# A change to a kernel

A Trainium2 kernel in raw Bass. Each change is traced through the code before it is run; then its result is given, and at the end why.

## The inputs

From the reference program:

~~~python
kernel_name = 'mk_seq_postln_d1_jaxref_r8_4a6538'
_drawn_inputs = setup_inputs
def setup_inputs(seed: int=0):
    np.random.seed(seed)
    _w = jnp.asarray
    def _L0_attn_setup():
        import jax, jax.numpy as jnp
        import numpy as np
        D_MODEL = 128
        NUM_HEADS = 16
        HEAD_DIM = D_MODEL // NUM_HEADS
        MAX_SEQ_LEN = 256
        def _rope_tables(seq_len, head_dim):
            inv_freq = 1.0 / 10000.0 ** (jnp.arange(0, head_dim, 2, dtype=jnp.float32) / head_dim)
            pos = jnp.arange(seq_len, dtype=jnp.float32)
            freqs = jnp.einsum('i,j->ij', pos, inv_freq)
            return (jnp.cos(freqs), jnp.sin(freqs))
        def _apply_rope(x, cos_half, sin_half):
            x_even = x[..., ::2]
            x_odd = x[..., 1::2]
            rot_even = x_even * cos_half - x_odd * sin_half
            rot_odd = x_even * sin_half + x_odd * cos_half
            return jnp.stack([rot_even, rot_odd], axis=-1).reshape(x.shape)
        key = jax.random.key(seed)
        ks = jax.random.split(key, 9)
        B, S = (2, 256)
        glorot = lambda k: jax.random.normal(k, (D_MODEL, D_MODEL), dtype=jnp.float32) * (1.0 / np.sqrt(D_MODEL))
        return {'x': jax.random.normal(ks[0], (B, S, D_MODEL), dtype=jnp.float32), 'wq': glorot(ks[1]), 'bq': jnp.zeros((D_MODEL,), jnp.float32), 'wk': glorot(ks[2]), 'bk': jnp.zeros((D_MODEL,), jnp.float32), 'wv': glorot(ks[3]), 'bv': jnp.zeros((D_MODEL,), jnp.float32), 'wo': glorot(ks[4]), 'bo': jnp.zeros((D_MODEL,), jnp.float32)}
    _L0_attn_in = _L0_attn_setup()
    def _L0_ffn_setup():
        import jax, jax.numpy as jnp
        import numpy as np
        H = 128
        E = 8
        B, S = (4, 256)
        key = jax.random.key(seed)
        k1, k2, k3, k4 = jax.random.split(key, 4)
        x = jax.random.normal(k1, (B, S, H), dtype=jnp.float32)
        wg = jax.random.normal(k2, (H, E), dtype=jnp.float32) * 0.02
        W = jax.random.normal(k3, (E, H, H), dtype=jnp.float32) * 0.02
        b = jax.random.normal(k4, (E, H), dtype=jnp.float32) * 0.02
        return {'x': x, 'wg': wg, 'W': W, 'b': b}
    _L0_ffn_in = _L0_ffn_setup()
    _d = {'L0_attn_x': _L0_attn_in['x'], 'L0_attn_wq': _L0_attn_in['wq'], 'L0_attn_bq': _L0_attn_in['bq'], 'L0_attn_wk': _L0_attn_in['wk'], 'L0_attn_bk': _L0_attn_in['bk'], 'L0_attn_wv': _L0_attn_in['wv'], 'L0_attn_bv': _L0_attn_in['bv'], 'L0_attn_wo': _L0_attn_in['wo'], 'L0_attn_bo': _L0_attn_in['bo'], 'L0_ffn_wg': _L0_ffn_in['wg'], 'L0_ffn_W': _L0_ffn_in['W'], 'L0_ffn_b': _L0_ffn_in['b']}
    _x0 = _d['L0_attn_x']
    _d['L0_attn_x'] = jax.random.normal(jax.random.fold_in(jax.random.key(seed), 1), (16, 256, 128), dtype=_x0.dtype)
    del _x0
    return _d
def setup_inputs(seed=0):
    import zlib
    import numpy as np
    out = dict(_drawn_inputs(seed))
    spreads = {'L0_attn_bq': (0.0, 0.456),
     'L0_attn_bk': (0.0, 0.573),
     'L0_attn_bv': (0.0, 0.1),
     'L0_attn_bo': (0.0, 0.1)}
    factors = {'L0_ffn_b': 8.0}
    for name, (base, spread) in spreads.items():
        noise = np.random.default_rng([zlib.crc32(name.encode()), seed]).standard_normal(out[name].shape)
        drawn = base * np.exp(spread * noise) if base else spread * noise
        out[name] = jnp.asarray(drawn.astype(out[name].dtype))
    for name, factor in factors.items():
        out[name] = (out[name] * factor).astype(out[name].dtype)
    return out
~~~

## The kernel

This version passes the check below. Parts that the changes do not touch are left out, as marked.

~~~python
import numpy as np
import concourse.bass as bass
from concourse import mybir
from contextlib import ExitStack
B, S, D = 16, 256, 128
H, HD = 16, 8
E = 8
TOK_TILES = S // 128
CAPACITY = B * S // E
GROUPS, GH = 4, 4
BLK = 32
NBLK = S // BLK
SCORE_ROWS = GH * 3 * HD
EPS = 1e-5
NEG = -3.0e9
BIG = float(2.0 ** 100)
SCALE = float(1.0 / np.sqrt(np.float32(HD)))
V_PITCH, V_ROW = 160, 640
V_WINDOW = [0, 96, 320, 416]
# ... lines 20 to 25 stand in the diff
    at = 0
    for name, w in (("ident", 128), ("before", 128), ("cos", S), ("sin", S), ("mask_a", BLK), ("mask_b", BLK),
                    ("stacked", BLK), ("head_cols", 128), ("head_is", GH), ("tie", E), ("max_sel", H)):
        CONSTS[name] = (at, w)
        at += w
    return at
NCONST = _layout()
def width(j):
    return S - BLK * j
# ... lines 35 to 41 left out
def columns_of(chunk):
    return sum(width(j) * len(gs) for j, gs in chunk)
def layer_kernel(nc, x, wq, bq, wk, bk, wv, bv, wo, bo, wg, W, b, const, expert_rows, out):
    f32, fr, bf = mybir.dt.float32, mybir.dt.float32r, mybir.dt.bfloat16
    ALU, ACT, AX = mybir.AluOpType, mybir.ActivationFunctionType, mybir.AxisListType
    x_t = x.rearrange("b (n p) d -> b p n d", p=128)
    out_t = out.rearrange("b (n p) d -> b p n d", p=128)
    shape = [B, GROUPS, GH, 3, HD, S]
    q_parts, k_parts = (nc.dram_tensor(f"{n}_parts", shape, f32, kind="Internal").ap() for n in "qk")
    q_turned, k_turned = (nc.dram_tensor(f"{n}_turned", shape, f32, kind="Internal").ap() for n in "qk")
    with ExitStack() as ctx:
        def sb(name, shape, dt=f32):
            return ctx.enter_context(nc.sbuf_tensor(name, shape, dt))
# ... lines 55 to 59 left out
        def C(name, rows=slice(0, 128)):
            at, w = CONSTS[name]
            return cst[rows, at:at + w]
        w_in = sb("w_in", [128, 5, 128])
        w_hi, w_lo = sb("w_hi", [128, 5, 128], fr), sb("w_lo", [128, 5, 128], fr)
# ... lines 65 to 85 stand in the diff
        x_in = sb("x_in", [128, 2, 128])
        xt_hi = [sb(f"xt_hi{p}", [128, S], fr) for p in range(2)]
        xt_lo = [sb(f"xt_lo{p}", [128, S], fr) for p in range(2)]
        rot = sb("rot", [128, 2, S])
        rot_hi, rot_lo = sb("rot_hi", [128, 2, S], fr), sb("rot_lo", [128, 2, S], fr)
        turn_hi, turn_lo = sb("turn_hi", [128, 2, S], fr), sb("turn_lo", [128, 2, S], fr)
        v_rows = sb("v_rows", [128, 2, 128])
        q_diag = [sb(f"q_diag{p}", [128, GROUPS, GH, S], fr) for p in range(2)]
# ... lines 94 to 112 stand in the diff
        chosen, chosen_f = sb("chosen", [128, 2, E], bf), sb("chosen_f", [128, 2, E])
        seen = sb("seen", [128, E], bf)
        kept, n_kept, gate_kept = sb("kept", [128, 2, E]), sb("n_kept", [128, 2]), sb("gate_kept", [128, 2])
        route = sb("route", [128, S], fr)
        ps_a = [pb(f"ps_a{i}", [128, 512]) for i in range(2)]
        ps_b = [pb(f"ps_b{i}", [128, 512]) for i in range(2)]
# ... lines 119 to 125 stand in the diff
            xt_ready qk_ready v_ready a_ready b_ready pv_ready y_ready x1t_ready logits_ready loc_ready
# ... lines 127 to 133 stand in the diff
        s_ = {n: sem(n) for n in names}
        def after(eng, name, t, per=1, k=0):
            n = t * per + k
            if isinstance(n, int):
                n = min(n, B * per)
                if n <= 0:
                    return
            eng.wait_ge(s_[name], n)
        def of_seq(v, t):
            return v[t] if isinstance(t, int) else v[bass.ds(t, 1)].squeeze(0)
        def diag_block(t, g, j):
            return t[:, g, :, :].rearrange("p h x -> p (h x)")[:, j:GH * S:NBLK]
        def has(t):
            return not isinstance(t, int) or 0 <= t < B
        block = ctx.enter_context(nc.Block())
        def all_steps(eng, step):
            for s in range(-1, 3):
                step(s, s % 2, lambda o: (s + o) // 2)
            with eng.Fori(0, (B - 4) // 2) as u:
                for k in range(2):
# ... lines 154 to 160 stand in the diff
            w = s_["w_loaded"]
            for i, a in ((0, wq), (2, wk), (4, wv)):
# ... lines 163 to 178 stand in the diff
                if has(a):
                    after(sp, "xt_ready", a)
                    sp.dma_start(x_in[:, :, :], of_seq(x_t, a)).then_inc(s_["x_loaded"], 16)
                if has(d):
                    after(sp, "xb_done", d)
                    sp.dma_start(x_res[:, :, :], of_seq(x_t, d)).then_inc(s_["res_loaded"], 16)
                if has(b):
                    after(sp, "pv_ready", b - 2, NCH, NCH)
                    kp, qp = of_seq(k_turned, b), of_seq(q_parts, b)
                    sp.dma_start(q_plain[p][0:SCORE_ROWS, :, :].bitcast(f32), qp.rearrange("g h t d x -> (h t d) g x"))\
                        .then_inc(s_[f"bops_loaded{p}"], 16)
                    for hl in range(GH):
                        sp.dma_start(k_diag[p][24 * hl:24 * hl + 24, :, hl, :].bitcast(f32),
                                     kp[:, hl].rearrange("g t d x -> (t d) g x")).then_inc(s_[f"bops_loaded{p}"], 16)
                if has(e):
                    after(sp, "out_done", e, 1, 1)
                    sp.dma_start(of_seq(out_t, e), y_out[:, :, :]).then_inc(s_["stored"], 16)
                if has(a):
                    for src, name, dsts in ((rot_hi, "rothi_done", ((0, q_parts, 0), (0, q_parts, 2), (1, k_parts, 0), (1, k_parts, 1))),
# ... lines 198 to 200 left out
                        after(sp, name, a, 1, 1)
                        for qk, dst, tau in dsts:
                            sp.dma_start(of_seq(dst, a)[:, :, tau].rearrange("g h d x -> (g h) d x"),
                                         src[:, qk, :].bitcast(f32)).then_inc(s_["parts_written"], 16)
                    after(sp, "parts_written", a, 192, 192)
                    qp, kp = of_seq(q_turned, a), of_seq(k_parts, a)
                    after(sp, "a_ready", a - 2, NCH, NCH)
                    sp.dma_start(k_plain[q][0:SCORE_ROWS, :, :].bitcast(f32), kp.rearrange("g h t d x -> (h t d) g x"))\
                        .then_inc(s_[f"aops_loaded{q}"], 16)
                    for hl in range(GH):
                        sp.dma_start(q_diag[q][24 * hl:24 * hl + 24, :, hl, :].bitcast(f32),
                                     qp[:, hl].rearrange("g t d x -> (t d) g x")).then_inc(s_[f"aops_loaded{q}"], 16)
                if has(b):
                    after(sp, "maxrows_done", b, 1, 1)
                    sp.dma_start(q_plain[p][SCORE_ROWS:128, :, :].bitcast(f32),
                                 max_rows[:, :].bitcast(f32).unsqueeze(1).broadcast_to([32, GROUPS, S]))\
                        .then_inc(s_["maxrows_loaded"], 16)
            all_steps(sp, step)
            after(sp, "out_done", B - 1, 1, 1)
            sp.dma_start(of_seq(out_t, B - 1), y_out[:, :, :]).then_inc(s_["stored"], 16)
            sp.wait_ge(s_["stored"], 16 * B)
        @block.gpsimd
        def _(pool):
            def inverse_deviation(mv, rs, n, d):
                after(pool, f"mv{n}_done", d, 2, 2)
                pool.nop(nofuse=True)
                pool.tensor_scalar(rs[:, :], mv[:, :, 1], EPS, None, ALU.add).then_inc(s_[f"ve{n}_done"], 1)
# ... lines 228 to 234 stand in the diff
                pool.memset(k_diag[p][:, :, :, :].bitcast(f32), 0.0)
                pool.memset(k_plain[p][:, :, :].bitcast(f32), 0.0)
                pool.memset(q_plain[p][:, :, :].bitcast(f32), 0.0).then_inc(s_["ready_pool"], 1)
            pool.memset(seen[:, :], 0.0).then_inc(s_["ready_pool"], 1)
            def step(s, p, half):
                a, b, c, d = s + 1, s, s - 1, s - 2
                if has(d):
                    after(pool, "res_loaded", d, 16, 16)
                    after(pool, "z1_done", d)
                    pool.tensor_tensor(x_bias[:, :, :], x_res[:, :, :],
                                       out_bias[:, :].unsqueeze(1).broadcast_to([128, 2, 128]), ALU.add)\
                        .then_inc(s_["xb_done"], 1)
                    inverse_deviation(mv1, rs1, 1, d)
                if has(a):
                    after(pool, "roped", a, 1, 1)
                    pool.tensor_tensor(rot[:, :, :], rot_c[:, :, :], rot_s[:, :, :], ALU.add).then_inc(s_["rot_done"], 1)
# ... lines 251 to 255 left out
                    pool.tensor_tensor(rot_lo[:, :, :], rot[:, :, :], rot_hi[:, :, :].bitcast(f32), ALU.subtract)\
                        .then_inc(s_["rotlo_done"], 1)
                if has(b):
                    after(pool, "vrows_done", b, 1, 1)
                    after(pool, "pv_ready", b - 2, NCH, NCH)
# ... lines 261 to 265 left out
                    for jj in range(4):
                        for hl in range(GH):
                            dst = v_diag[p][BLK * hl:BLK * hl + BLK, jj:NBLK:4, :].rearrange("p t (g c) -> p t g c", c=V_PITCH)
                            src = v_rows[BLK * jj:BLK * jj + BLK, :, :].rearrange("p t (g c) -> p t g c", g=GROUPS)
                            last = pool.tensor_copy(dst[:, :, :, HD * hl:HD * hl + HD], src[:, :, :, HD * hl:HD * hl + HD])
                    last.then_inc(s_["v_done"], 1)
                    after(pool, "v_done", b, 1, 1)
                if has(d):
                    after(pool, "loc_ready", d, 1, 1)
                    for t in range(TOK_TILES):
                        pool.tensor_tensor(seen[:, :], seen[:, :], chosen[:, t, :], ALU.add).then_inc(s_["seen_done"], 1)
# ... lines 277 to 281 left out
        def _(act):
            act.wait_ge(s_["c_loaded"], 16)
            act.wait_ge(s_["ready_pool"], 3)
            for p in range(2):
                for g in range(GROUPS):
                    last = act.activation(
                        k_diag[p][SCORE_ROWS:128, g, :, :],
                        C("max_sel", slice(SCORE_ROWS, 128))[:, GH * g:GH * g + GH].unsqueeze(2).broadcast_to([32, GH, S]),
                        ACT.Copy)
                last.then_inc(s_["ready_act"], 1)
            def step(s, p, half):
                a, b, c, d = s + 1, s, s - 1, s - 2
                q = 1 - p
                for slot in range(SLOTS):
                    k = slot - B_SLOT
                    if has(c) and 0 <= k < NCH:
                        n = columns_of(CHUNKS[k])
                        after(act, "b_ready", c, NCH, k + 1)
                        after(act, "pv_ready", c, NCH, k + 1 - PR)
                        act.activation(probs[:, k % PR, 0:n], ps_b[k % 2][:, 0:n], ACT.Exp, scale=SCALE)\
                            .then_inc(s_["exp_done"], 1)
                    if slot == 2 and has(a):
                        after(act, "xt_ready", a, 1, 1)
                        after(act, "v_ready", a - 2, 1, 1)
                        act.activation(xt_hi[q][:, :], ps_m[:, 1, 0:S], ACT.Copy).then_inc(s_["xh_done"], 1)
                    if slot == 6 and has(d):
                        after(act, "x1t_ready", d, 1, 1)
                        act.activation(x1t_hi[:, :], ps_n[:, 0:S], ACT.Copy).then_inc(s_["x1h_done"], 1)
                    if slot == 8 and has(b):
                        after(act, "v_ready", b, 1, 1)
                        after(act, "v_done", b)
                        act.activation(v_rows[:, :, :], ps_m[:, 0, 0:256].rearrange("p (t c) -> p t c", t=2), ACT.Copy)\
                            .then_inc(s_["vrows_done"], 1)
                    if slot in (7, 9) and has(a):
                        src, dst, n, m = (rot_hi, turn_hi, "rothi_done", "turnhi_done") if slot == 7 else \
# ... lines 317 to 319 left out
                        act.activation(dst[:, :, :].rearrange("p i (r j) -> p i j r", j=NBLK),
                                       src[:, :, :].bitcast(f32).rearrange("p i (j r) -> p i j r", j=NBLK), ACT.Copy)\
                            .then_inc(s_[m], 1)
                    if slot == 9 and has(d):
                        after(act, "below_done", d, 1, 1)
                        act.activation(e_gate[:, :, :], below[:, :, :], ACT.Exp).then_inc(s_["egate_done"], 1)
# ... lines 326 to 340 stand in the diff
            dve.wait_ge(s_["c_loaded"], 16)
            for p in range(2):
# ... lines 343 to 354 stand in the diff
                    dve.tensor_scalar(dst[:, :, 0], src[:, :, 1], -1.0, None, ALU.mult)
# ... lines 356 to 369 stand in the diff
            dve.tensor_copy(bias_cols[:, :], ps_n[:, 0:5]).then_inc(s_["w_dve"], 1)
            dve.wait_ge(s_["w_dve"], 3)
            dve.tensor_copy(bv_wide[:, :], bias_cols[:, 4:5].broadcast_to([128, 128])).then_inc(s_["w_dve"], 1)
            dve.wait_ge(s_["w_ps_ready"], 2)
            dve.tensor_copy(we_hi[:, :, :], ps_m[:, :, :].rearrange("p a (e f) -> p (a e) f", e=4)).then_inc(s_["w_dve"], 1)
            dve.wait_ge(s_["w_dve"], 5)
            dve.tensor_tensor(we_lo[:, :, :], ps_m[:, :, :].rearrange("p a (e f) -> p (a e) f", e=4),
                              we_hi[:, :, :].bitcast(f32), ALU.subtract)
            dve.wait_ge(s_["w_ps_ready"], 3)
            dve.tensor_copy(out_bias[:, :], ps_n[:, 0:128]).then_inc(s_["w_dve"], 1)
            def norm_stats(z, st, mv, n, d):
                for t in range(2):
                    dve.bn_stats(st[:, t, :], z[:, t, :]).then_inc(s_[f"st{n}_done"], 1)
                for t in range(2):
# ... lines 384 to 389 stand in the diff
                for t in range(2):
                    last = dve.tensor_scalar(y_out[:, t, :], z2[:, t, :], mv2[:, t, 0:1], rs2[:, t:t + 1],
                                             ALU.subtract, ALU.mult)
                last.then_inc(s_["out_done"], 1)
            def step(s, p, half):
                a, b, c, d, e = s + 1, s, s - 1, s - 2, s - 3
                q = 1 - p
                for slot in range(SLOTS):
                    k = slot - A_SLOT
                    if has(b) and 0 <= k < NCH:
                        after(dve, "a_ready", b, NCH, k + 1)
# ... lines 401 to 403 left out
                        for j, gs in CHUNKS[k]:
                            n = len(gs) * width(j)
                            last = dve.tensor_reduce(row_max[:, NBLK - 1 - j, gs[0]:gs[-1] + 1],
                                                     ps_a[k % 2][:, col:col + n].rearrange("p (g x) -> p g x", g=len(gs)),
# ... lines 408 to 413 stand in the diff
                        after(dve, "xh_done", a, 1, 1)
                        dve.tensor_tensor(xt_lo[q][:, :], ps_m[:, 1, 0:S], xt_hi[q][:, :].bitcast(f32), ALU.subtract)\
                            .then_inc(s_["xl_done"], 1)
                    if slot == 2 and has(d):
                        after(dve, "y_ready", d, 1, 1)
                        after(dve, "xb_done", d, 1, 1)
                        dve.tensor_tensor(z1[:, :, :], ps_m[:, 0, 0:2 * 128].rearrange("p (t f) -> p t f", t=2),
                                          x_bias[:, :, :], ALU.add).then_inc(s_["z1_done"], 1)
                        after(dve, "z1_done", d, 1, 1)
                        norm_stats(z1, st1, mv1, 1, d)
                    if slot == 3 and has(d):
                        after(dve, "rs1_done", d, 1, 1)
                        for t in range(2):
                            dve.tensor_scalar(x1[:, t, :], z1[:, t, :], mv1[:, t, 0:1], rs1[:, t:t + 1],
                                              ALU.subtract, ALU.mult).then_inc(s_["x1_done"], 1)
                    if slot == 4 and has(a):
                        after(dve, "qk_ready", a, 1, 1)
                        after(dve, "rot_done", a)
                        for i in range(2):
                            dve.scalar_tensor_tensor(out=rot_c[:, i, :], in0=ps_m[:, 0, S * i:S * i + S],
                                                     scalar=bias_cols[:, 2 * i:2 * i + 1], in1=C("cos"),
                                                     op0=ALU.add, op1=ALU.mult)
                            last = dve.scalar_tensor_tensor(out=rot_s[:, i, :], in0=ps_m[:, 1, S * i:S * i + S],
                                                            scalar=bias_cols[:, 2 * i + 1:2 * i + 2], in1=C("sin"),
                                                            op0=ALU.add, op1=ALU.mult)
                        last.then_inc(s_["roped"], 1)
                    if slot == 6 and has(d):
                        after(dve, "x1h_done", d, 1, 1)
                        dve.tensor_tensor(x1t_lo[:, :], ps_n[:, 0:S], x1t_hi[:, :].bitcast(f32), ALU.subtract)\
# ... lines 443 to 451 stand in the diff
                                                 in1=C("tie").unsqueeze(1).broadcast_to([128, 2, E]),
                                                 op0=ALU.is_ge, op1=ALU.mult).then_inc(s_["rank_done"], 1)
                        after(dve, "rank_done", d, 1, 1)
                        dve.tensor_reduce(first[:, :], rank[:, :, :], AX.X, ALU.max).then_inc(s_["first_done"], 1)
                        after(dve, "first_done", d, 1, 1)
                        after(dve, "seen_done", d, 2)
                        dve.tensor_tensor(chosen[:, :, :], rank[:, :, :], first[:, :].unsqueeze(2).broadcast_to([128, 2, E]),
                                          ALU.is_equal)
                        dve.tensor_tensor(chosen_f[:, :, :], rank[:, :, :], first[:, :].unsqueeze(2).broadcast_to([128, 2, E]),
                                          ALU.is_equal).then_inc(s_["chosen_done"], 1)
                    if slot == 10 and has(d):
                        after(dve, "egate_done", d, 1, 1)
                        dve.tensor_reduce(e_sum[:, :], e_gate[:, :, :], AX.X, ALU.add).then_inc(s_["gate_sum"], 1)
                        after(dve, "gate_sum", d, 1, 1)
                        dve.reciprocal(gate[:, :], e_sum[:, :]).then_inc(s_["gate_done"], 1)
                        after(dve, "loc_ready", d, 1, 1)
                        dve.tensor_scalar(route[0:E, :], ps_route, -1.0, BIG, ALU.add, ALU.mult)
                        dve.scalar_tensor_tensor(out=kept[:, :, :], in0=ps_loc, scalar=float(CAPACITY),
                                                 in1=chosen_f[:, :, :], op0=ALU.is_lt, op1=ALU.mult)\
                            .then_inc(s_["route_done"], 1)
                        after(dve, "route_done", d, 1, 1)
                        dve.tensor_reduce(n_kept[:, :], kept[:, :, :], AX.X, ALU.add).then_inc(s_["nkept_done"], 1)
                        after(dve, "nkept_done", d, 1, 1)
                        dve.tensor_tensor(gate_kept[:, :], n_kept[:, :], gate[:, :], ALU.mult).then_inc(s_["gk_done"], 1)
                    if slot == 11 and has(b):
                        after(dve, "a_taken", b, NCH, NCH)
                        dve.tensor_tensor(max_wide[:, :, :].rearrange("p i (g h) -> p (i g) h", g=GROUPS),
                                          row_max[:, :, :].rearrange("p i g -> p (i g)").unsqueeze(2).broadcast_to([128, NBLK * GROUPS, GH]),
                                          C("head_is").unsqueeze(1).broadcast_to([128, NBLK * GROUPS, GH]), ALU.mult)\
                            .then_inc(s_["widened"], 1)
                        after(dve, "widened", b, 1, 1)
                        dve.tensor_copy(max_parts[:, :, 0:H], max_wide[:, :, :]).then_inc(s_["parted"], 1)
# ... lines 484 to 497 stand in the diff
                        dve.tensor_reduce(y_sel[:, t, :], ps_m[:, :, :].rearrange("p a (e f) -> p f (a e)", e=4),
                                          AX.X, ALU.max).then_inc(s_["moe_taken"], 1)
                        after(dve, "moe_taken", d, 2, t + 1)
                        after(dve, "gk_done", d, 1, 1)
                        dve.scalar_tensor_tensor(out=z2[:, t, :], in0=y_sel[:, t, :], scalar=gate_kept[:, t:t + 1],
                                                 in1=x1[:, t, :], op0=ALU.mult, op1=ALU.add).then_inc(s_["z2_done"], 1)
# ... lines 504 to 509 left out
        def _(pe):
            pe.wait_ge(s_["w_dve"], 2)
            for i in range(5):
                mm = pe.matmul(ps_n[:, i:i + 1], bias_rows[0:1, i, :], one[0:1, 0:1], start=(i == 0), stop=True, skip_group_check=True)
            mm.then_inc(s_["w_ps_ready"], 1)
            for e in range(E):
# ... lines 516 to 527 stand in the diff
                pe.matmul(out, sh, ml, start=False, stop=False, skip_group_check=True)
                return pe.matmul(out, sl, mh, start=False, stop=stop, skip_group_check=True)
            def masks(dst, chunk, rows, at_end):
                col = 0
                for j, gs in chunk:
# ... lines 533 to 539 stand in the diff
            def step(s, p, half):
                a, b, c, d = s + 1, s, s - 1, s - 2
                q = 1 - p
                for slot in range(SLOTS):
                    k = slot - B_SLOT
                    if has(c) and 0 <= k < NCH:
                        if k == 0:
                            after(pe, f"bops_loaded{q}", half(-1), 80, 80)
                            after(pe, "maxrows_loaded", c, 16, 16)
                        after(pe, "exp_done", c, NCH, k - 1)
# ... lines 550 to 556 stand in the diff
                            after(pe, f"aops_loaded{p}", half(0), 80, 80)
                        after(pe, "a_taken", b, NCH, k - 1)
# ... lines 559 to 565 stand in the diff
                        if k == 0:
                            after(pe, "v_done", c, 1, 1)
                            after(pe, "normed", c, 2)
                        for j, g, col in parts_of(CHUNKS[k]):
                            mm = pe.matmul(ps_pv[:, g // 2, BLK * j:S], v_diag[q][:, j, V_WINDOW[g]:V_WINDOW[g] + 128],
                                           probs[:, k % PR, col:col + width(j)], start=(j == 0 and g == 0),
                                           stop=(k == NCH - 1), skip_group_check=True)
                        mm.then_inc(s_["pv_ready"], 1)
                    if slot == 2 and has(a):
                        after(pe, "x_loaded", a, 16, 16)
                        after(pe, "moe_taken", d - 1, 2, 2)
                        after(pe, "vrows_done", b - 1, 1, 1)
                        for t in range(2):
                            mm = pe.transpose(ps_m[:, 1, 128 * t:128 * t + 128], x_in[:, t, :], C("ident"))
                        mm.then_inc(s_["xt_ready"], 1)
                    if slot == 2 and has(d):
# ... lines 582 to 590 stand in the diff
                        if has(d):
                            after(pe, "z1_done", d, 1, 1)
                        for i in range(2):
                            for o in range(2):
                                mm = three(ps_m[:, o, S * i:S * i + S], (w_hi[:, 2 * i + o, :], w_lo[:, 2 * i + o, :]),
                                           (xt_hi[q][:, :], xt_lo[q][:, :]), i == 0, i == 1)
                        mm.then_inc(s_["qk_ready"], 1)
                    if slot == 5 and has(d):
                        after(pe, "x1_done", d, 2, 2)
                        after(pe, "maxrows_done", b)
                        for t in range(2):
                            mm = pe.transpose(ps_n[:, 128 * t:128 * t + 128], x1[:, t, :], C("ident"))
                        mm.then_inc(s_["x1t_ready"], 1)
                    if slot == 6 and has(b):
# ... lines 605 to 608 left out
                        for t in range(2):
                            tok = slice(128 * t, 128 * t + 128)
                            mm = three(ps_m[:, 0, tok], (xt_hi[p][:, tok], xt_lo[p][:, tok]),
                                       (w_hi[:, 4, :], w_lo[:, 4, :]), t == 0, t == 1)
                        mm.then_inc(s_["v_ready"], 1)
# ... lines 614 to 622 stand in the diff
                        after(pe, "seen_done", d, 2)
                        for t in range(2):
                            terms = [(before_bf, chosen[:, t, :]), (ones_bf, seen[:, :])] + [(ones_bf, chosen[:, 0, :])] * t
                            for i, (l, r) in enumerate(terms):
                                pe.matmul(ps_loc[:, t, :], l[:, :], r, start=(t == 0 and i == 0), stop=(i == len(terms) - 1),
                                          skip_group_check=True)
                        for t in range(2):
                            mm = pe.transpose(ps_route[:, 128 * t:128 * t + 128], chosen_f[:, t, :], C("ident"))
                        mm.then_inc(s_["loc_ready"], 1)
                    if slot == 12 and has(b):
# ... lines 633 to 640 stand in the diff
                        t = (slot - 11) // 2
                        if t == 0:
                            if has(b):
                                after(pe, "vrows_done", b, 1, 1)
                        else:
                            after(pe, "moe_taken", d, 2, 1)
                        for h in range(2):
                            o = ps_m[:, h, :].rearrange("p (e f) -> p e f", e=4)
                            tok = slice(128 * t, 128 * t + 128)
                            three(o, (x1t_hi[:, tok], x1t_lo[:, tok]), (we_hi[:, 4 * h:4 * h + 4, :], we_lo[:, 4 * h:4 * h + 4, :]),
# ... lines 651 to 653 left out
                            mm = pe.matmul(ps_m[:, h, :], route[:, tok], route_rows[:, 512 * h:512 * h + 512],
                                           start=False, stop=True, skip_group_check=True)
                        mm.then_inc(s_["moe_ready"], 1)
            all_steps(pe, step)
def constants():
    c = np.zeros((128, NCONST), np.float32)
    def put(name, v, rows=slice(0, 128)):
        at, w = CONSTS[name]
        c[rows, at:at + w] = v
    p = np.arange(128)
    put("ident", np.eye(128))
    put("before", (p[:, None] < p[None, :]))
    inv_freq = (np.float32(1) / np.float32(10000) ** (np.arange(0, HD, 2, dtype=np.float32) / np.float32(HD))).astype(np.float32)
    freqs = (np.arange(S, dtype=np.float32)[None, :] * inv_freq[:, None]).astype(np.float32)
    rows = (p % HD) // 2
    put("cos", np.cos(freqs[rows].astype(np.float64)))
    put("sin", np.sin(freqs[rows].astype(np.float64)))
    r, col = p % BLK, np.arange(BLK)
    put("mask_a", np.where(col[None, :] > r[:, None], NEG, 0.0))
    put("mask_b", np.where(col[None, :] < r[:, None], NEG, 0.0))
    put("stacked", r[:, None] == col[None, :])
    put("head_cols", (p[:, None] // BLK) == ((p[None, :] // HD) % GH))
    put("head_is", (p[:, None] // BLK) == np.arange(GH)[None, :])
    put("tie", (E - np.arange(E))[None, :])
    put("max_sel", -((np.arange(32)[:, None] % H) == np.arange(H)[None, :]).astype(np.float32), slice(SCORE_ROWS, 128))
    sel = np.repeat(np.eye(E, dtype=np.float32), 128, axis=1)
# ... lines 680 to 682 left out
def kernel(**inputs):
# ... lines 684 to 696 left out
    args.append(nc.dram_tensor("out_0_dram", (B, S, D), _mybir.dt.float32, kind="ExternalOutput").ap())
# ... lines 698 to 700 left out
~~~

## The check

Each version is built for the chip and then run in the instruction-level simulator with its race detector on. The run must end, and the outputs must be finite and agree with the reference within bounds. A version can fail by a data race, a semaphore race, a deadlock, NaN or inf, wrong values, a read of memory that it has not written, or a refusal by the build. The simulator fills memory that was never written with NaN and refuses most reads of bytes that still belong to an earlier tile. The race detector takes semaphore waits and drains, with what follows from them, as order. Queue order serves between TensorE's matmuls and transposes, except in the row-tile case below; on another engine it does not order a compute instruction's write after an earlier compute instruction's read, whatever the distance. It also counts as data races, when nothing orders them, two engines on one PSUM bank and 32-partition quadrant, reads included; two matmuls from different row tiles of one tiling mode into one bank and quadrant; and two Pool instructions in which different Q7 cores both read or both write the same 16 partitions, the cores being counted from each operand's start partition. A wait on an engine's compute instruction covers its earlier compute instructions. Most reads of SBUF or PSUM bytes last written under another tensor's name are refused, padding included.

## Change 1, to the kernel above

~~~diff
--- before.py
+++ after.py
@@ -20,6 +20,7 @@
 CHUNKS = [[(j, (2 * h, 2 * h + 1))] for j in range(4) for h in range(2)]
 CHUNKS += [[(4, (0, 1, 2, 3))], [(5, (0, 1, 2, 3)), (7, (0, 1, 2, 3))], [(6, (0, 1, 2, 3))]]
 NCH = len(CHUNKS)
+TILE_DONE = [1 + max(k for k, c in enumerate(CHUNKS) if any(j < n for j, _ in c)) for n in (NBLK // 2, NBLK)]
 A_SLOT, B_SLOT, PV_SLOT, SLOTS = 0, 2, 3, NCH + 3
 CONSTS = {}
 def _layout():
@@ -65,21 +66,20 @@
         bias_rows = sb("bias_rows", [1, 6, 128])
         bias_cols = sb("bias_cols", [128, 5])
         bv_wide = sb("bv_wide", [128, 128])
-        wo_plain = sb("wo_plain", [128, 128])
-        wo_rows = sb("wo_rows", [128, 2, 128])
+        wo_in = sb("wo_in", [128, 128])
         out_bias = sb("out_bias", [128, 128])
         PR = 3
         probs = sb("probs", [128, PR, 512])
         w_exp = probs[:, 0:2, :].rearrange("p a (e f) -> p (a e) f", f=128)
         we_hi, we_lo = sb("we_hi", [128, E, 128], fr), sb("we_lo", [128, E, 128], fr)
         wg_in = sb("wg_in", [128, E])
-        wg_hi, wg_lo = sb("wg_hi", [128, E], fr), sb("wg_lo", [128, E], fr)
+        wg_parts = sb("wg_parts", [128, 2, E], fr)
         rot_cs = sb("rot_cs", [128, 2, 2, S])
         rot_c, rot_s = rot_cs[:, 0], rot_cs[:, 1]
         rows_in = rot_cs[:, :, :, :].rearrange("p a b x -> p (a b x)")
         b_row = sb("b_row", [1, E * 128])
         route_rows = sb("route_rows", [128, E * 128], fr)
-        ident_r, mask_a_r, mask_b_r = sb("ident_r", [128, 128], fr), sb("mask_a_r", [128, BLK], fr), sb("mask_b_r", [128, BLK], fr)
+        ident_bf, mask_a_bf, mask_b_bf = sb("ident_bf", [128, 128], bf), sb("mask_a_bf", [128, BLK], bf), sb("mask_b_bf", [128, BLK], bf)
         stacked_r = sb("stacked_r", [128, BLK], fr)
         before_bf, ones_bf = sb("before_bf", [128, 128], bf), sb("ones_bf", [128, 128], bf)
         one, minus_half = sb("one", [1, 128]), sb("minus_half", [128, 2])
@@ -94,19 +94,20 @@
         k_plain = [sb(f"k_plain{p}", [128, GROUPS, S], fr) for p in range(2)]
         row_max = sb("row_max", [128, NBLK, GROUPS])
         max_wide = sb("max_wide", [128, NBLK, H])
-        max_parts = sb("max_parts", [128, NBLK, 128], fr)
+        max_parts = sb("max_parts", [128, NBLK, 2 * H], fr)
         max_rows = sb("max_rows", [32, S], fr)
         v_diag = [sb(f"v_diag{p}", [128, NBLK, V_ROW]) for p in range(2)]
         k_diag = [sb(f"k_diag{p}", [128, GROUPS, GH, S], fr) for p in range(2)]
         q_plain = [sb(f"q_plain{p}", [128, GROUPS, S], fr) for p in range(2)]
         inv_den = sb("inv_den", [128, 2, S])
-        attn = sb("attn", [128, 2, S])
+        attn = sb("attn", [128, S])
         x_res, x_bias = sb("x_res", [128, 2, 128]), sb("x_bias", [128, 2, 128])
         z1, x1, z2 = sb("z1", [128, 2, 128]), sb("x1", [128, 2, 128]), sb("z2", [128, 2, 128])
         y_sel, y_out = sb("y_sel", [128, 2, 128]), sb("y_out", [128, 2, 128])
         st1, mv1, rs1 = sb("st1", [128, 2, 6]), sb("mv1", [128, 2, 2]), sb("rs1", [128, 2])
         st2, mv2, rs2 = sb("st2", [128, 2, 6]), sb("mv2", [128, 2, 2]), sb("rs2", [128, 2])
         x1t_hi, x1t_lo = sb("x1t_hi", [128, S], fr), sb("x1t_lo", [128, S], fr)
+        logits = sb("logits", [128, 2, E])
         top, below, e_gate = sb("top", [128, 2]), sb("below", [128, 2, E]), sb("e_gate", [128, 2, E])
         e_sum, gate = sb("e_sum", [128, 2]), sb("gate", [128, 2])
         rank, first = sb("rank", [128, 2, E]), sb("first", [128, 2])
@@ -119,7 +120,7 @@
         ps_pv = pb("ps_pv", [128, 2, S])
         ps_m = pb("ps_m", [128, 2, 512])
         ps_n = pb("ps_n", [128, 512])
-        ps_log = ps_n[:, 0:2 * E].rearrange("p (t e) -> p t e", t=2)
+        ps_log = ps_n[:, 0:4 * E].rearrange("p (t w e) -> p t w e", t=2, w=2)
         ps_loc = ps_n[:, 32:32 + 2 * E].rearrange("p (t e) -> p t e", t=2)
         ps_route = ps_n[0:E, 64:64 + S]
         names = """w_loaded c_loaded x_loaded res_loaded parts_written aops_loaded0 aops_loaded1 bops_loaded0 bops_loaded1 maxrows_loaded stored
@@ -127,7 +128,7 @@
             ex_ready moe_ready w_ps_ready
             xh_done exp_done x1h_done egate_done maxrows_done
             a_taken xl_done roped v_done max_done widened parted den_done normed z1_done st1_done mv1_done rs1_done
-            x1_done x1l_done top_done below_done gate_sum gate_done rank_done first_done chosen_done kept_done nkept_done
+            x1_done x1l_done logits_done top_done below_done gate_sum gate_done rank_done first_done chosen_done kept_done nkept_done
             gk_done route_done moe_taken z2_done st2_done mv2_done rs2_done out_done
             ve1_done ve2_done turnhi_done turnlo_done vrows_done rot_done rothi_done rotlo_done xb_done chosenbf_done seen_done
             ready_dve ready_pool ready_act swapped split_hi w_dve""".split()
@@ -154,7 +155,7 @@
                     step(u * 2 + (3 + k), (3 + k) % 2, lambda o: u + (3 + k + o) // 2)
             for s in range(B - 1, B + 2):
                 step(s, s % 2, lambda o: (s + o) // 2)
-        N_WEIGHT_DMAS = 7 + 5 + 4 + 4
+        N_WEIGHT_DMAS = 12
         @block.sync
         def _(sp):
             sp.dma_start(cst[:, :], const).then_inc(s_["c_loaded"], 16)
@@ -163,16 +164,12 @@
                 sp.dma_start(w_in[:, i, :], a).then_inc(w, 16)
             for i, a in ((0, bq), (2, bk), (4, bv), (5, bo)):
                 sp.dma_start(bias_rows[:, i, :], a.rearrange("(o n) -> o n", o=1)).then_inc(w, 16)
-            sp.dma_start(wo_plain[:, :], wo).then_inc(w, 16)
+            sp.dma_start(wo_in[:, :], wo).then_inc(w, 16)
             sp.dma_start(wg_in[:, :], wg).then_inc(w, 16)
             sp.dma_start(w_exp[:, :, :], W.rearrange("e f h -> f e h")).then_inc(w, 16)
             sp.dma_start(b_row[:, :], b.rearrange("(o e) f -> o (e f)", o=1)).then_inc(w, 16)
             sp.wait_ge(s_["ready_pool"], 1)
             sp.dma_start(rows_in[0:E, :], expert_rows).then_inc(w, 16)
-            for gp in range(2):
-                for par in range(2):
-                    g = 2 * gp + par
-                    sp.dma_start(wo_rows[64 * par:64 * par + 32, gp, :], wo[32 * g:32 * g + 32, :]).then_inc(w, 16)
             def step(s, p, half):
                 a, b, c, d, e = s + 1, s, s - 1, s - 2, s - 3
                 q = 1 - p
@@ -228,7 +225,6 @@
                 after(pool, f"ve{n}_done", d, 1, 1)
                 pool.tensor_tensor(rs[:, :], rs[:, :], minus_half[:, :], ALU.pow).then_inc(s_[f"rs{n}_done"], 1)
             pool.memset(minus_half[:, :], -0.5)
-            pool.memset(wo_rows[:, :, :], 0.0)
             pool.memset(rows_in[:, :], 0.0).then_inc(s_["ready_pool"], 1)
             for p in range(2):
                 pool.memset(q_diag[p][:, :, :, :].bitcast(f32), 0.0)
@@ -326,15 +322,16 @@
                 if has(b):
                     after(act, "ex_ready", b, 1, 1)
                     after(act, "maxrows_loaded", b, 16)
-                    act.activation(max_rows[:, :], ps_n[0:32, 0:S], ACT.Copy).then_inc(s_["maxrows_done"], 1)
+                    for i in range(4):
+                        last = act.activation(max_rows[:, :].rearrange("m (i2 i r) -> m i i2 r", i2=2, i=4)[:, i],
+                                              ps_n[32 * i:32 * i + 32, 0:2 * BLK].rearrange("m (i2 r) -> m i2 r", i2=2), ACT.Copy)
+                    last.then_inc(s_["maxrows_done"], 1)
             all_steps(act, step)
         @block.vector
         def _(dve):
             dve.memset(one[:, :], 1.0)
             dve.memset(ones_bf[:, :], 1.0)
-            dve.memset(attn[:, :, :], 0.0)
             dve.memset(route[:, :].bitcast(f32), 1.0)
-            dve.memset(max_parts[:, :, :].bitcast(f32), 0.0)
             for p in range(2):
                 dve.memset(v_diag[p][:, :, :], 0.0).then_inc(s_["ready_dve"], 1)
             dve.wait_ge(s_["ready_dve"], 2)
@@ -343,12 +340,12 @@
                 for g in range(GROUPS):
                     dve.tensor_copy(v_diag[p][:, :, V_PITCH * g + 32:V_PITCH * g + 64],
                                     C("head_cols")[:, 0:32].unsqueeze(1).broadcast_to([128, NBLK, 32]))
-            dve.tensor_copy(ident_r[:, :], C("ident"))
-            dve.tensor_copy(mask_a_r[:, :], C("mask_a"))
-            dve.tensor_copy(mask_b_r[:, :], C("mask_b"))
+            dve.tensor_copy(ident_bf[:, :], C("ident"))
+            dve.tensor_copy(mask_a_bf[:, :], C("mask_a"))
+            dve.tensor_copy(mask_b_bf[:, :], C("mask_b"))
             dve.tensor_copy(stacked_r[:, :], C("stacked"))
             dve.tensor_copy(before_bf[:, :], C("before")).then_inc(s_["w_dve"], 1)
-            dve.wait_ge(s_["w_loaded"], 16 * 16)
+            dve.wait_ge(s_["w_loaded"], 16 * N_WEIGHT_DMAS)
             for i in (0, 2):
                 for t, rows in ((w_in, 128), (bias_rows, 1)):
                     src, dst = (t[0:rows, i + o, :].rearrange("p (m two) -> p m two", two=2) for o in (0, 1))
@@ -356,14 +353,14 @@
                     last = dve.tensor_copy(dst[:, :, 1], src[:, :, 0])
             last.then_inc(s_["swapped"], 1)
             dve.wait_ge(s_["swapped"], 1)
-            for hi, full in ((w_hi, w_in), (wg_hi, wg_in)):
-                dve.tensor_copy(hi.ap(), full.ap())
+            dve.tensor_copy(w_hi[:, :, :], w_in[:, :, :])
+            dve.tensor_copy(wg_parts[:, 0, :], wg_in[:, :])
             dve.tensor_copy(route_rows[:, :], rows_in[:, :]).then_inc(s_["split_hi"], 1)
             dve.wait_ge(s_["split_hi"], 1)
             dve.tensor_copy(route_rows[32:33, :], b_row[:, :]).then_inc(s_["split_hi"], 1)
             dve.wait_ge(s_["split_hi"], 2)
             dve.tensor_tensor(route_rows[64:65, :], b_row[:, :], route_rows[32:33, :].bitcast(f32), ALU.subtract)
-            dve.tensor_tensor(wg_lo[:, :], wg_in[:, :], wg_hi[:, :].bitcast(f32), ALU.subtract)
+            dve.tensor_tensor(wg_parts[:, 1, :], wg_in[:, :], wg_parts[:, 0, :].bitcast(f32), ALU.subtract)
             dve.tensor_tensor(w_lo[:, :, :], w_in[:, :, :], w_hi[:, :, :].bitcast(f32), ALU.subtract)\
                 .then_inc(s_["w_dve"], 1)
             dve.wait_ge(s_["w_ps_ready"], 1)
@@ -384,6 +381,18 @@
                     after(dve, f"st{n}_done", d, 2, t + 1)
                     dve.nop(nofuse=True)
                     dve.bn_aggr(mv[:, t, :], st[:, t, :]).then_inc(s_[f"mv{n}_done"], 1)
+            def normalise(c, t):
+                after(dve, "pv_ready", c, NCH, TILE_DONE[t])
+                if t == 0:
+                    after(dve, "y_ready", c)
+                tok = slice(128 * t, 128 * t + 128)
+                dve.reciprocal(inv_den[:, :, tok], ps_pv[:, :, tok]).then_inc(s_["den_done"], 1)
+                after(dve, "den_done", c, 2, t + 1)
+                for g in range(GROUPS):
+                    gp, at = g // 2, 64 * (g % 2)
+                    last = dve.tensor_tensor(attn[32 * g:32 * g + 32, tok], ps_pv[at:at + 32, gp, tok],
+                                             inv_den[at + 32:at + 64, gp, tok], ALU.mult)
+                last.then_inc(s_["normed"], 1)
             def output(e):
                 after(dve, "rs2_done", e, 1, 1)
                 after(dve, "stored", e, 16)
@@ -408,6 +417,8 @@
                                                      AX.X, ALU.max)
                             col += n
                         last.then_inc(s_["a_taken"], 1)
+                    if slot == 0 and has(d):
+                        normalise(d, 1)
                     if slot == 1 and has(e):
                         output(e)
                     if slot == 2 and has(a):
@@ -443,9 +454,12 @@
                             .then_inc(s_["x1l_done"], 1)
                     if slot == 8 and has(d):
                         after(dve, "logits_ready", d, 1, 1)
-                        dve.tensor_reduce(top[:, :], ps_log, AX.X, ALU.max).then_inc(s_["top_done"], 1)
+                        dve.tensor_reduce(logits[:, :, :], ps_log.rearrange("p t w e -> p t e w"), AX.X, ALU.add)\
+                            .then_inc(s_["logits_done"], 1)
+                        after(dve, "logits_done", d, 1, 1)
+                        dve.tensor_reduce(top[:, :], logits[:, :, :], AX.X, ALU.max).then_inc(s_["top_done"], 1)
                         after(dve, "top_done", d, 1, 1)
-                        dve.tensor_tensor(below[:, :, :], ps_log, top[:, :].unsqueeze(2).broadcast_to([128, 2, E]),
+                        dve.tensor_tensor(below[:, :, :], logits[:, :, :], top[:, :].unsqueeze(2).broadcast_to([128, 2, E]),
                                           ALU.subtract).then_inc(s_["below_done"], 1)
                         after(dve, "below_done", d, 1, 1)
                         dve.scalar_tensor_tensor(out=rank[:, :, :], in0=below[:, :, :], scalar=0.0,
@@ -484,14 +498,8 @@
                         after(dve, "parted", b, 2, 1)
                         dve.tensor_tensor(max_parts[:, :, H:2 * H], max_wide[:, :, :], max_parts[:, :, 0:H].bitcast(f32),
                                           ALU.subtract).then_inc(s_["parted"], 1)
-                    if slot == 13 and has(c):
-                        after(dve, "pv_ready", c, NCH, NCH)
-                        after(dve, "y_ready", c)
-                        dve.reciprocal(inv_den[:, :, :], ps_pv[:, :, :]).then_inc(s_["den_done"], 1)
-                        after(dve, "den_done", c, 1, 1)
-                        for par in range(2):
-                            dve.tensor_tensor(attn[64 * par:64 * par + 32, :, :], ps_pv[64 * par:64 * par + 32, :, :],
-                                              inv_den[64 * par + 32:64 * par + 64, :, :], ALU.mult).then_inc(s_["normed"], 1)
+                    if slot == 11 and has(c):
+                        normalise(c, 0)
                     if slot in (12, 13) and has(d):
                         t = slot - 12
                         after(dve, "moe_ready", d, 2, t + 1)
@@ -516,12 +524,12 @@
                 mm = pe.transpose(ps_m[:, e // 4, 128 * (e % 4):128 * (e % 4) + 128], w_exp[:, e, :], C("ident"))
             mm.then_inc(s_["w_ps_ready"], 1)
             pe.wait_ge(s_["w_dve"], 4)
-            pe.matmul(ps_n[:, 0:128], bv_wide[:, :], wo_plain[:, :], start=True, stop=False)
+            pe.matmul(ps_n[:, 0:128], bv_wide[:, :], wo_in[:, :], start=True, stop=False)
             pe.matmul(ps_n[:, 0:128], one[0:1, :], bias_rows[0:1, 5, :], start=False, stop=True).then_inc(s_["w_ps_ready"], 1)
             pe.wait_ge(s_["w_dve"], 6)
             pe.wait_ge(s_["ready_pool"], 4)
             pe.wait_ge(s_["ready_act"], 2)
-            pe.wait_ge(s_["w_loaded"], 16 * 16)
+            pe.wait_ge(s_["w_loaded"], 16 * N_WEIGHT_DMAS)
             def three(out, st, mv, start, stop):
                 (sh, sl), (mh, ml) = st, mv
                 pe.matmul(out, sh, mh, start=start, stop=False, skip_group_check=True)
@@ -533,7 +541,7 @@
                     n = len(gs) * width(j)
                     v = dst[:, col:col + n].rearrange("p (g x) -> p g x", g=len(gs))
                     v = v[:, :, width(j) - BLK:width(j)] if at_end else v[:, :, 0:BLK]
-                    mm = pe.matmul(v, ident_r[:, :], rows[:, :].unsqueeze(1).broadcast_to([128, len(gs), BLK]),
+                    mm = pe.matmul(v, ident_bf[:, :], rows[:, :].unsqueeze(1).broadcast_to([128, len(gs), BLK]),
                                    start=False, stop=True, skip_group_check=True)
                     col += n
                 return mm
@@ -550,7 +558,7 @@
                         for i, (j, g, col) in enumerate(parts_of(CHUNKS[k])):
                             pe.matmul(ps_b[k % 2][:, col:col + width(j)], diag_block(k_diag[q], g, j),
                                       q_plain[q][:, g, BLK * j:S], start=(i == 0), stop=False, skip_group_check=True)
-                        masks(ps_b[k % 2], CHUNKS[k], mask_b_r, False).then_inc(s_["b_ready"], 1)
+                        masks(ps_b[k % 2], CHUNKS[k], mask_b_bf, False).then_inc(s_["b_ready"], 1)
                     k = slot - A_SLOT
                     if has(b) and 0 <= k < NCH:
                         if k == 0:
@@ -559,7 +567,7 @@
                         for i, (j, g, col) in enumerate(parts_of(CHUNKS[k])):
                             pe.matmul(ps_a[k % 2][:, col:col + width(j)], diag_block(q_diag[p], g, NBLK - 1 - j),
                                       k_plain[p][:, g, 0:width(j)], start=(i == 0), stop=False, skip_group_check=True)
-                        masks(ps_a[k % 2], CHUNKS[k], mask_a_r, True).then_inc(s_["a_ready"], 1)
+                        masks(ps_a[k % 2], CHUNKS[k], mask_a_bf, True).then_inc(s_["a_ready"], 1)
                     k = slot - PV_SLOT
                     if has(c) and 0 <= k < NCH:
                         after(pe, "exp_done", c, NCH, k + 1)
@@ -582,9 +590,8 @@
                         after(pe, "moe_taken", d - 1, 2, 2)
                         after(pe, "normed", d, 2, 2)
                         for t in range(2):
-                            for gp in range(2):
-                                mm = pe.matmul(ps_m[:, 0, 128 * t:128 * t + 128], attn[:, gp, 128 * t:128 * t + 128],
-                                               wo_rows[:, gp, :], start=(t == 0 and gp == 0), stop=(gp == 1), skip_group_check=True)
+                            mm = pe.matmul(ps_m[:, 0, 128 * t:128 * t + 128], attn[:, 128 * t:128 * t + 128], wo_in[:, :],
+                                           start=(t == 0), stop=True, skip_group_check=True)
                         mm.then_inc(s_["y_ready"], 1)
                     if slot == 4 and has(a):
                         after(pe, "xl_done", a, 1, 1)
@@ -614,9 +621,9 @@
                     if slot == 7 and has(d):
                         after(pe, "x1l_done", d, 1, 1)
                         for t in range(2):
-                            for i, (xa, wb) in enumerate(((x1t_hi, wg_hi), (x1t_hi, wg_lo), (x1t_lo, wg_hi), (x1t_lo, wg_lo))):
-                                mm = pe.matmul(ps_log[:, t, :], xa[:, 128 * t:128 * t + 128], wb[:, :],
-                                               start=(t == 0 and i == 0), stop=(i == 3), skip_group_check=True)
+                            for i, xa in enumerate((x1t_hi, x1t_lo)):
+                                mm = pe.matmul(ps_log[:, t], xa[:, 128 * t:128 * t + 128], wg_parts[:, :, :],
+                                               start=(t == 0 and i == 0), stop=(i == 1), skip_group_check=True)
                         mm.then_inc(s_["logits_ready"], 1)
                     if slot == 9 and has(d):
                         after(pe, "chosen_done", d, 1, 1)
@@ -633,8 +640,9 @@
                         after(pe, "parted", b, 2, 2)
                         if has(d):
                             after(pe, "route_done", d, 1, 1)
-                        for i in range(NBLK):
-                            mm = pe.matmul(ps_n[:, BLK * i:BLK * i + BLK], max_parts[:, i, :], stacked_r[:, :],
+                        for i in range(NBLK // 4):
+                            mm = pe.matmul(ps_n[:, BLK * i:BLK * i + BLK],
+                                           max_parts[:, 4 * i:4 * i + 4, :].rearrange("p i m -> p (i m)"), stacked_r[:, :],
                                            start=(i == 0), stop=True, skip_group_check=True)
                         mm.then_inc(s_["ex_ready"], 1)
                     if slot in (11, 13) and has(d):
~~~

### Trace

1. The hunks, in order.
- `TILE_DONE` is a new list indexed by token tile.
- Buffers: `wo_in` replaces `wo_plain` and `wo_rows`; `wg_parts` [128,2,8] replaces `wg_hi/lo`; the identity and masks become bf16.
- `max_parts` narrows to 32 columns per block, `attn` to [128,S]; `logits` is new.
- `ps_log` widens to columns 0:32 of `ps_n`; semaphore `logits_done` is new.
- `N_WEIGHT_DMAS` is 12; the four `wo_rows` DMAs and the memset go.
- ACT copies `max_rows` in four pieces from `ps_n`.
- DVE setup drops the memsets of `attn` and `max_parts`; the waits use `N_WEIGHT_DMAS`.
- `normalise(c, t)` is new, called at slot 11 for (c,0) and at slot 0 for (d,1); the slot 13 block goes.
- The logits path sums two halves first.
- PE: bf16 masks, y with one matmul per tile, logits with two, max transposes with two.

2. Does the DMA count agree? Loads on `w`: 3 (`wq, wk, wv`), 4 biases, `wo`, `wg`, `W`, `b` (4), `rows_in` (1). The sum is 12, so the full value is 192, and both waits use 16 * 12. Waiting for the full total means every transfer has landed.

3. Do the bf16 masks change values or legality? `ident_bf` and `mask_*_bf` are written by DVE before the `before_bf` copy that increments `w_dve`, and PE waits `w_dve` 6. Both operands of that matmul are bf16 with fp32 output in PSUM. NEG rounds slightly in bf16 and still masks; 0 and 1 are exact.

4. The max path. `max_parts[:, 4*i:4*i+4, :]` flattens to 4 x 32 = 128 contiguous columns, all written by the `parted` instructions (0:H and H:2H), so the dropped memset leaves nothing unwritten. Trip i=0 puts blocks 0..3 on partitions 32*0..32*3 at columns 0:32; i=1 puts blocks 4..7 at columns 32:64. ACT piece i reads partitions 32i, columns (i2, r), into column 128*i2 + 32*i + r, which is block 4*i2 + i. The mapping is right, and `maxrows_done` is incremented on the last piece.

5. The logits path. Moving `wg_parts` is [128,2,8] and output `ps_log[:, t]` is 16 columns; t=0,i=0 has start, and t=1,i=0 finds its bits cleared and overwrites. The sum over w gives hi·hi + lo·hi + hi·lo + lo·lo, as before. The two later DVE readers use SBUF `logits` behind `logits_done`. `ps_loc` begins at column 32, just past the 32 columns of `ps_log`. Values agree.

6. The attention layout. g = 2*gp + par; `attn[32*g]` takes `ps_pv[64*par, gp]`, times `inv_den[64*par+32]`. `wo_in` rows 32g are wo's own rows, so the contraction is right. Each product has one PSUM input and one SBUF input, so the two-SBUF-input quadrant rule does not arise. All of `attn` is written (four g by two tiles), which covers the removed memset.

7. `TILE_DONE` by hand. `CHUNKS` 0..7 carry j = 0,0,1,1,2,2,3,3; chunk 8 is j=4, chunk 9 is j=5 and 7, chunk 10 is j=6. So NCH = 11 and TILE_DONE = [8, 11]. Matmul j writes `ps_pv[:, g // 2, BLK * j:S]`, and j >= 4 starts at column 128, so tokens 0..127 are final after eight chunks. By value, the early read is sound.

8. Is the early read also safe for the bank? `ps_pv` is `[128, 2, S]` fp32: 2 * 256 * 4 = 2048 bytes, exactly one bank. Each PV matmul has 128 stationary columns (`V_WINDOW[g]` to +128) and writes all four quadrants. `normalise(c, 0)` waits only `pv_ready` >= 11c + 8, then DVE reads `ps_pv[:, :, tok]` on all partitions by the reciprocal, then by four products. PV chunks 8, 9, 10 then still write columns 128..255 of each half (`g // 2`) of that bank, in PE slots 11, 12, 13 (PV_SLOT = 3). Disjoint columns do not help: the Trainium skill's PSUM page says that two engines on one bank and quadrant collide whatever the address.

9. Does anything hold PE chunk 8 until DVE has read? The PV block waits `exp_done` k+1, and for k == 0 only, `v_done` and `normed`. `exp_done` 9 comes from ACT, which waits `b_ready` and `pv_ready` k + 1 - 3 = 6. Neither passes through `den_done` or `normed`. PE slot 12 waits `parted`, which DVE increments before `normalise(c, 0)` in slot 11, so that covers nothing. PE slot 13 waits `moe_taken`, which is after the reads on DVE, but that block follows PV chunk 10 in the slot, so chunks 8 to 10 are already issued.

10. Is DVE instead held until chunk 10 is done? Its waits before the reads include `a_ready` up to chunk 10 (PE slot 10, before PV chunk 7), `loc_ready` (PE slot 9), and `pv_ready` 8. None of its waits there follows PV chunk 8. First trip: s=1, c=0, DVE waits `pv_ready` >= 8 while PE may run chunk 8 as soon as `exp_done` is 9. Middle trips and s=16 (c=15) have the same shape. In the removed block, `pv_ready` NCH closed exactly this pair.

11. The other half, `normalise(d, 1)`, waits `pv_ready` 11d + 11, and the next sequence's PV chunk 0 waits `normed` 2c, that is both halves. `y_ready` at t = 0 orders the `attn` rewrite, and y waits `normed` 2d + 2. No cycle appears: DVE's slot 0 wait needs only the previous step's PE slot 13.

12. Ranking. Builds, counts and values seem sound. The reads of step 8 against the PV writes of chunks 8 to 10 on the `ps_pv` bank have no order either way, from the first sequence on. The forecast is a data race reported as a PSUM bank conflict.

Verdict before the run: it fails with a data race (chance of passing: 4 in 100).

### Result

The version failed with a data race.

~~~text
PsumBankConflict: PSUM bank conflict (core 0): DVE READ(ps_pv) and the earlier PE WRITE(ps_pv) both use PSUM bank 4, partitions 0-31, and nothing orders them: the earlier instruction is PE instruction #218 and engine DVE is only synchronized with PE instructions through #204.
Prior Instruction I-2304 :  PE Matmult out=[dt.float32@ps_pv_set+384:[[512, 128], [1, 128]]] in=[dt.float32@probs_set+1408:[[1536, 128], [1, 128]], dt.float32@v_diag0_set+2976:[[5120, 128], [1, 128]]] start_tensor_calc=False stop_tensor_calc=False tile_size=(128, 128) tile_position=(0, 0)  update:S[pv_ready]++1
Current Instruction I-1303 : DVE Reciprocal wait:S[pv_ready]>=8 out=[dt.float32@inv_den_set:[[512, 128], [256, 2], [1, 128]]] in=[dt.float32@ps_pv_set:[[512, 128], [256, 2], [1, 128]]]  update:S[den_done]++1
~~~

## Trying a fix

Steps 8 and 9 found this fault: the `Reciprocal` waiting `pv_ready` >= 8 meets PE #218 at `ps_pv` column 384, on bank 4, while DVE is synchronized only through #204. The repair must hold chunk 8 behind the first half's last product, which keeps the early read.

~~~diff
--- before.py
+++ after.py
@@ -575,4 +575,6 @@
                             after(pe, "v_done", c, 1, 1)
                             after(pe, "normed", c, 2)
+                        if k == TILE_DONE[0]:
+                            after(pe, "normed", c, 2, 1)
                         for j, g, col in parts_of(CHUNKS[k]):
                             mm = pe.matmul(ps_pv[:, g // 2, BLK * j:S], v_diag[q][:, j, V_WINDOW[g]:V_WINDOW[g] + 128],
~~~

PE waits `normed` 2c + 1 before chunk 8, so the reciprocal and products precede chunks 8 to 10; the second half waits for all eleven. The new risk is a deadlock, but DVE reaches the first half on waits such as `a_ready` 11, `loc_ready` and `pv_ready` 8, all from PE slots up to 10, while chunk 8 is in slot 11. A second fault hidden by the first remains possible, though the traced counts and layouts hold. Chance of passing: 88 in 100.

The patched version passed the check.

The run confirms that the one `normed` wait removes the reported conflict and that no deadlock or second fault shows in the simulator; the patched version was not run on a chip. The patch cures the fault: DVE's reads for the first half now precede PV chunk 8. It gives up overlap between those reads and the last three chunks, which the bank rule forbids anyway. A DVE wait for all eleven chunks would also order the pair, without the early read.

## Why change 1 failed

The deciding rule is in the check's text and in the Trainium skill's PSUM page: two engines on one bank and quadrant at the same time collide, disjoint columns included, and the check counts any such pair that nothing orders. Final values in the read columns are therefore no protection. Before the change, the slot 13 block waited `NCH, NCH`, so no PV write of that sequence was still to come. On a chip an actual overlap raises `PSUM_COLLISION` and can return wrong data.

The trace in hindsight. The forecast was right, by the true cause. Steps 8 to 10 decided it, and their conclusions hold. Step 8's "waits only" leaves out the `y_ready` wait at t = 0 that step 11 names; PE signals it in slot 2, before PV chunk 8, so it orders nothing here. The message confirms the pair for chunk 8; chunks 9 and 10 against the same reads were not reported. The patched version keeps the narrower `max_parts`, the bf16 masks, the logits halves, the `attn` layout and the early first half, so its pass settles those doubts for the simulator. It also bears out step 7: the first half still reads after eight chunks, and the outputs agree.

To carry over. When a read of PSUM is moved ahead of the end of an accumulation because its own columns are final, check whether the other engine's remaining writes touch the same 2 KiB bank and quadrant; if they do, each of those writes must be ordered either before the read or after it.
